# A change to a kernel

A Trainium2 kernel in raw Bass. Each change is traced through the code before it is run; then its result is given, and at the end why.

## The inputs

From the reference program:

~~~python
kernel_name = 'mk_conv_seq_d2_conv_nhwc512_r4_3c9ce2'
~~~

The reference program's inputs, by name, type and shape:

~~~text
x: float32 [4, 32, 32, 128]
L0_conv_attn_mask: float32 [16, 64, 64]
L0_conv_norm1_g: float32 [128]
L0_conv_norm1_b: float32 [128]
L0_conv_qkv_w: float32 [384, 128]
L0_conv_qkv_b: float32 [384]
L0_conv_proj_w: float32 [128, 128]
L0_conv_proj_b: float32 [128]
L0_conv_norm2_g: float32 [128]
L0_conv_norm2_b: float32 [128]
L0_conv_fc1_w: float32 [1024, 128]
L0_conv_fc1_b: float32 [1024]
L0_conv_fc2_w: float32 [128, 512]
L0_conv_fc2_b: float32 [128]
L1_conv_Wq: float32 [128, 16]
L1_conv_bq: float32 [16]
L1_conv_Wk: float32 [128, 16]
L1_conv_bk: float32 [16]
L1_conv_Wv: float32 [128, 128]
L1_conv_bv: float32 [128]
L1_conv_gamma: float32 [1]
~~~

## The kernel

This version passes the check below. Parts that the changes do not touch are left out, as marked.

~~~python
from contextlib import ExitStack
import concourse.bass as bass
import numpy as np
from concourse import mybir
F32 = mybir.dt.float32
F16 = mybir.dt.float16
BF16 = mybir.dt.bfloat16
ALU = mybir.AluOpType
ACT = mybir.ActivationFunctionType
AX = mybir.AxisListType
B, H, W, DIM = 4, 32, 32, 128
WIN, SHIFT = 8, 4
HEADS, HD = 16, 8
NWIN = (H // WIN) * (W // WIN)
WTOK = WIN * WIN
PAIRS = NWIN * B // 2
TOK = B * H * W
CHUNK = 512
CHUNKS = TOK // CHUNK
TPC = CHUNK // 128
HIDDEN = 4 * DIM
HBLK = HIDDEN // 128
# ... lines 23 to 26 left out
WSCALE = 64.0
MSCALE = 256.0
RSCALE = 1024.0
ROWS = 32
HP = HEADS // 2
MAXROW = 3 * HD
def at(start, size):
    return bass.ds(start, size)
def build(nc, t):
    ctx = ExitStack()
    with ctx:
        def sb(name, shape, dt=F32):
            return ctx.enter_context(nc.sbuf_tensor(name, shape, dt))
        def sem(name):
            return ctx.enter_context(nc.semaphore(name))
# ... lines 42 to 44 left out
        gains = sb("gains", [128, 4])
        w_scaled = sb("w_scaled", [128, 2 * HIDDEN])
# ... lines 47 to 51 left out
        ident = sb("ident", [128, 128])
        ident16 = sb("ident16", [128, 128], F16)
# ... lines 54 to 56 left out
        proj_w16 = sb("proj_w16", [128, 2, DIM], F16)
        proj_b = sb("proj_b", [128, DIM])
        fc1_w = sb("fc1_w", [128, 2 * HIDDEN])
        fc1_w16 = sb("fc1_w16", [128, 2, 2 * HIDDEN], F16)
        fc1_b = sb("fc1_b", [128, 2 * HBLK])
        fc1_bias = sb("fc1_bias", [128, 2 * HBLK])
        fc2_w = sb("fc2_w", [128, HBLK, DIM])
        fc2_ws = sb("fc2_ws", [128, HBLK, DIM])
        cols = sb("cols", [128, 4])
        fg_w = sb("fg_w", [128, 2, 64])
        fg_b = sb("fg_b", [64, 4])
# ... lines 68 to 80 stand in the diff
        q_rows = until_mlp.enter_context(nc.sbuf_tensor("q_rows", [128, 2, HEADS, ROWS], F16))
        k_rows = until_mlp.enter_context(nc.sbuf_tensor("k_rows", [128, 2, HEADS, ROWS], F16))
        k_t = until_mlp.enter_context(nc.sbuf_tensor("k_t", [128, 2, 4, 4, 128], F16))
        ps = ctx.enter_context(nc.psum_tensor("ps", [128, 8, 512], F32))
# ... lines 85 to 88 left out
        rest_loaded = sem("rest_loaded")
        x_loaded = [sem(f"x_loaded{c}") for c in range(CHUNKS)]
# ... lines 91 to 100 left out
        proj_w_lo = sem("proj_w_lo")
# ... lines 102 to 107 left out
        fc1_b_sum = sem("fc1_b_sum")
        fc1_b_ready = sem("fc1_b_ready")
        fc1_w_scaled = sem("fc1_w_scaled")
        fc1_w_hi = sem("fc1_w_hi")
        fc1_w_lo = sem("fc1_w_lo")
        fc2_w_ready = sem("fc2_w_ready")
# ... lines 114 to 144 left out
        rec_done = sem("rec_done")
        norm_done = sem("norm_done")
        def wait(eng, s, value):
# ... lines 148 to 153 stand in the diff
            stats = tmp("stats", [128, CHUNKS, TPC, 6])
            mv = tmp("mv", [128, CHUNKS, TPC, 2])
            veps = tmp("veps", [128, CHUNKS, TPC])
            rstd = tmp("rstd", [128, CHUNKS, TPC])
            nmean = tmp("nmean", [128, CHUNKS, TPC])
            nmr = tmp("nmr", [128, CHUNKS, TPC])
# ... lines 160 to 167 left out
            q_t = tmp("q_t", [128, 2, 4, 128], F16)
            q_t2 = tmp("q_t2", [128, 2, 4, 128], F16)
            mx = tmp("mx", [128, 2, HEADS])
            e_buf = tmp("e_buf", [128, 2, HEADS, WTOK])
# ... lines 172 to 178 stand in the diff
            t2_ps = ps[:, T2_BANK, 0:256].bitcast(F16).rearrange("p (c q) -> p c q", c=4)
            pv_ps = ps[:, PV_BANK, 0:HP * 4 * (HD + 1)].rearrange("p (h e r d) -> p h e r d", h=HP, e=2, r=2)
            FIRST, LAST = -2, PAIRS + 2
            LOOP_FROM, LOOP_TO = 4, PAIRS - 2
            EARLY = 3
            def nothing(c):
                pass
            def peeled(body, norm, low, turn, numbers):
                for n in numbers:
# ... lines 188 to 191 left out
                    if c < CHUNKS:
                        turn(c)
                    if c + 1 < CHUNKS:
# ... lines 195 to 210 stand in the diff
                for j in groups:
                    rows = slice(ROWS * j, ROWS * j + ROWS)
# ... lines 213 to 220 stand in the diff
                    sp.dma_start(x_all[:, TPC * c:TPC * c + TPC, :],
                                 t["x"][:, TPC * c:TPC * c + TPC, :]).then_inc(x_loaded[c], 16)
                for dst, name in REST:
                    sp.dma_start(dst[:], t[name]).then_inc(rest_loaded, 16)
            @block.tensor
            def _(pe):
                def ln_turn(c):
# ... lines 228 to 264 left out
                def turn(out, rows):
# ... lines 266 to 269 left out
                def body(n, it, u, parts):
# ... lines 271 to 275 left out
                    if valid(n, -2):
                        wait(pe, rope_done, n + 2)
                        pe.wait_ge(ln_ready, (n + 2) // TPC + 1 if isinstance(n, int) and n < LOOP_FROM else CHUNKS)
                        project(qkv_ps[:, 0:2 * DIM], n + 2, slice(0, 2 * DIM)).then_inc(qk_done, 1)
                    if valid(n, 0):
# ... lines 281 to 283 left out
                        scores(S_BANK, queries(q_t, u), keys(u), it, 0, parts).then_inc(s_done, 1)
                    if valid(n, 1):
                        wait(pe, q2_ready, n)
                        wait(pe, exp_done, n - 1)
                        scores(ST_BANK, keys(v), queries(q_t2, v), it if u else it - 1, 1, parts).then_inc(st_done, 1)
                    if valid(n, -1):
                        wait(pe, lo_done, n + 2)
                        wait(pe, kd_ready, n + 1)
                        wait(pe, ka_ready, n + 1)
# ... lines 293 to 299 stand in the diff
                        last.then_inc(fc1_b_sum, 1)
                    if valid(n, 3):
                        wait(pe, plo_done, n - 2)
                        wait(pe, norm_done, n - 3)
                        pe.wait_ge(ln_ready, CHUNKS)
# ... lines 305 to 311 left out
                    if valid(n, 1):
                        wait(pe, vlo_done, n - 1)
                        wait(pe, q2_ready, n)
                        project(v_ps, n - 1, slice(2 * DIM, 3 * DIM)).then_inc(v_done, 1)
                    if valid(n, 0):
                        wait(pe, mlo_done, n + 1)
                        wait(pe, q2_ready, n)
                        turn(t2_ps, q_rows[:, u]).then_inc(t2_done, 1)
                first_steps(pe, lambda n, it, u: body(n, it, u, 1), turn=ln_turn)
                pe.wait_ge(mask_hi, 1)
                pe.wait_ge(mask_known, 1)
# ... lines 323 to 331 stand in the diff
                    dve.memset(rows[:].bitcast(F32), 0.0).then_inc(rows_set, 1)
                dve.wait_ge(rows_set, 3)
                dve.memset(k_rows[:, :, :, MAXROW:MAXROW + 2], MSCALE).then_inc(rows_set, 1)
# ... lines 335 to 355 left out
                dve.tensor_scalar(gains[:], g1b1[:], WSCALE, None, ALU.mult).then_inc(gains_ready, 1)
# ... lines 357 to 381 left out
                def body(n, it, u):
# ... lines 383 to 391 left out
                    if valid(n, 0):
# ... lines 393 to 400 left out
                        dve.scalar_tensor_tensor(out=lo, in0=mx[:, u, :], scalar=-1.0 / MSCALE, in1=hi,
                                                 op0=ALU.mult, op1=ALU.subtract).then_inc(mlo_done, 1)
                    if valid(n, 2):
                        dve.wait_ge(vhi_done, n - 1)
                        for e in range(2):
                            rows = slice(64 * e, 64 * e + 64)
# ... lines 407 to 414 left out
                    if valid(n, 3):
                        i = n - 3
                        dve.wait_ge(pv_done, n - 2)
                        for r in range(2):
                            rows = slice(64 * r, 64 * r + 64)
# ... lines 420 to 422 left out
                        for r in range(2):
                            rows = slice(64 * r, 64 * r + 64)
                            last = dve.tensor_tensor(
                                a_all[rows, at(i, 1)].rearrange("p a e h d -> p h (a e) d"),
# ... lines 427 to 433 stand in the diff
                    act.dma_start(dst[:], t[name]).then_inc(const_loaded, 16)
                for dst, name in ((g1b1, "g1b1"), (qkv_w, "qkv_w"), (qkv_b, "qkv_b")):
                    act.dma_start(dst[:], t[name]).then_inc(qkv_loaded, 16)
                act.dma_start(mask_f[:], t["mask"]).then_inc(mask_loaded, 16)
# ... lines 438 to 441 left out
                def ln_hi_of(c):
# ... lines 443 to 447 left out
                def ln_turned_of(c):
                    act.wait_ge(ln_turned, c + 1)
                    copy(xn_all[:, TPC * c:TPC * c + TPC].rearrange("p t s q -> p (t s q)"),
                         ps[:, PV_BANK, :].bitcast(F16)).then_inc(ln_ready, 1)
# ... lines 452 to 474 left out
                def body(n, it, u):
# ... lines 476 to 487 left out
                    if valid(n, 1):
                        act.wait_ge(v_done, n)
                        wait(act, pv_done, n - 2)
                        for e in range(2):
                            rows = slice(64 * e, 64 * e + 64)
# ... lines 493 to 495 left out
                    if valid(n, -2):
# ... lines 497 to 499 left out
                        copy(k_rows[:, u].rearrange("p h (r d) -> p h r d", d=HD)[:, :, 0:3:2, :],
                             rot[:, u, 1].unsqueeze(2).broadcast_to([128, HEADS, 2, HD])).then_inc(hi_done, 1)
                    if valid(n, 1):
# ... lines 503 to 509 stand in the diff
                                                   (v_hi[0:64, :, :, 0, :, HD:HD + 1], WSCALE),
                                                   (v_hi[64:128, :, :, 1, :, HD:HD + 1], WSCALE))):
                    if k >= 1:
                        pool.wait_ge(v_set, k)
                    pool.memset(part, value).then_inc(v_set, 1)
                pool.wait_ge(v_set, 4)
                pool.wait_ge(const_loaded, 32)
                def ln_rstd_of(c):
                    pool.wait_ge(ln_stats, 2 * c + 2)
                    pool.tensor_tensor(veps[:, c, :], mv[:, c, :, 1], ln_const[:, 1, :], ALU.add).then_inc(ln_pool, 1)
                    pool.tensor_tensor(nmean[:, c, :], mv[:, c, :, 0], ln_const[:, 2, :], ALU.mult).then_inc(ln_pool, 1)
                    pool.wait_ge(ln_pool, 3 * c + 2)
                    pool.tensor_tensor(rstd[:, c, :], veps[:, c, :], ln_const[:, 0, :], ALU.pow).then_inc(ln_pool, 1)
                    pool.wait_ge(ln_pool, 3 * c + 3)
                    pool.tensor_tensor(nmr[:, c, :], nmean[:, c, :], rstd[:, c, :], ALU.mult).then_inc(ln_rstd, 1)
                def ln_lo_of(c):
# ... lines 526 to 541 left out
                def norm(c):
# ... lines 543 to 548 left out
                    if c + 1 == CHUNKS:
                        pool.wait_ge(proj_w_hi, 1)
                        pool.tensor_tensor(proj_w16[:, 1, :], proj_ws[:], proj_w16[:, 0, :], ALU.subtract)\
                            .then_inc(proj_w_lo, 1)
# ... lines 553 to 560 left out
                def body(n, it, u):
                    v = 1 - u
                    if valid(n, -1):
                        pool.wait_ge(hi_done, n + 2)
                        pool.tensor_tensor(q_rows[:, v, :, 16:24], rot[:, v, 0], q_rows[:, v, :, 0:8], ALU.subtract)
                        pool.memset(q_rows[:, v, :, MAXROW:MAXROW + 2], 0.0)
                        pool.tensor_tensor(k_rows[:, v, :, 8:16], rot[:, v, 1], k_rows[:, v, :, 0:8], ALU.subtract)\
                            .then_inc(lo_done, 1)
                    if valid(n, -2):
                        pool.wait_ge(rope_done, n + 3)
                        wait(pool, hi_done, n + 1)
                        pool.tensor_tensor(
                            rot[:, u].rearrange("p a h (s d) -> p (a h) s d", s=2),
                            ta[:, u].rearrange("p a h (s d) -> p (a h) s d", s=2),
                            tb[:, u].rearrange("p a h (s d) -> p (a h) s d", s=2)[:, :, ::-1, :], ALU.add)\
                            .then_inc(r_done, 1)
# ... lines 577 to 855 stand in the diff
        fg_ready = sem("fg_ready")
        v4_done = sem("v4_done")
        v4_ready = sem("v4_ready")
# ... lines 859 to 876 left out
        with ExitStack() as st:
            def tmp(name, shape, dt=F32):
                return st.enter_context(nc.sbuf_tensor(name, shape, dt))
# ... lines 880 to 899 left out
            def steps(eng, body):
                for b in range(-1, B):
                    body(b, b // 2, b % 2, b >= 0, b + 1 < B)
# ... lines 903 to 1066 left out
            def _(sp):
                for u in range(2):
                    sp.sem_inc(stored[u], 32)
                def body(b, half, u, cur, nxt):
                    if cur:
                        for k in range(2):
                            sp.wait_ge(o_ready, b * 2 + k + 1)
                            sp.dma_start(t["out"][at(b, 1), :, 512 * k:512 * k + 512].rearrange("a p n -> (a p) n"),
                                         ob[:, u, 512 * k:512 * k + 512]).then_inc(stored[u], 16)
                steps(sp, body)
                for u in range(2):
                    sp.wait_ge(stored[u], 32 * (B // 2 + 1))
# ... lines 1079 to 1083 left out
    rows = np.broadcast_to(ang[:, None, :], (WIN, WIN, d1)).reshape(WTOK, d1)
    cols = np.broadcast_to(ang[None, :, :], (WIN, WIN, d1)).reshape(WTOK, d1)
# ... lines 1086 to 1110 left out
    fc1_b = L0("fc1_b").reshape(2 * HBLK, 128).T
# ... lines 1112 to 1133 left out
        "fg_w": np.stack([np.tile(L1("Wq"), (1, 4)), np.tile(L1("Wk"), (1, 4))], 1),
        "fg_b": np.stack([np.tile(L1("bq"), 4), np.tile(L1("bk"), 4), lo_f, lo_g], 1),
# ... lines 1136 to 1150 left out
~~~

## The check

Each version is built for the chip and then run in the instruction-level simulator with its race detector on. The run must end, and the outputs must be finite and agree with the reference within bounds. A version can fail by a data race, a semaphore race, a deadlock, NaN or inf, wrong values, a read of memory that it has not written, or a refusal by the build. The simulator fills memory that was never written with NaN and refuses most reads of bytes that still belong to an earlier tile.

## Change 1, to the kernel above

~~~diff
--- before.py
+++ after.py
@@ -68,13 +68,29 @@
         wv = sb("wv", [128, DIM])
         ln_const = sb("ln_const", [128, 3, TPC])
         ones = sb("ones", [128, 128])
-        mask_f = sb("mask_f", [128, 2, NWIN, WTOK])
-        mask16 = sb("mask16", [128, 3, 2, NWIN, WTOK], BF16)
         mask_max = sb("mask_max", [128, 1])
         mask_any = sb("mask_any", [128, 1])
         x_all = sb("x_all", [128, PAIRS, DIM])
         a_all = sb("a_all", [128, PAIRS, 2, HP, HD])
+        ah = sb("ah", [128, 2, TPC, 128], F16)
+        al = sb("al", [128, 2, TPC, 128], F16)
+        a_t = sb("a_t", [128, 2, TPC, 2, 128], F16)
+        xb = sb("xb", [128, 2, TPC, DIM])
+        x1 = sb("x1", [128, 2, TPC, DIM])
+        stats2 = sb("stats2", [128, 2, TPC, 6])
+        mv2 = sb("mv2", [128, 2, TPC, 2])
+        veps2 = sb("veps2", [128, 2, TPC])
+        rstd2 = sb("rstd2", [128, 2, TPC])
+        nmean2 = sb("nmean2", [128, 2, TPC])
+        nmr2 = sb("nmr2", [128, 2, TPC])
+        yn = sb("yn", [128, 2, CHUNK])
+        yh = sb("yh", [128, 2, CHUNK], F16)
+        yl = sb("yl", [128, 2, CHUNK], F16)
+        y_t = sb("y_t", [128, 2, 2, CHUNK], F16)
+        wait_here = sb("wait_here", [128, 1])
         until_mlp = ExitStack()
+        mask_f = until_mlp.enter_context(nc.sbuf_tensor("mask_f", [128, 2, NWIN, WTOK], F32))
+        mask16 = until_mlp.enter_context(nc.sbuf_tensor("mask16", [128, 3, 2, NWIN, WTOK], BF16))
         xn_all = until_mlp.enter_context(nc.sbuf_tensor("xn_all", [128, PAIRS, 2, 128], F16))
         v_hi = until_mlp.enter_context(nc.sbuf_tensor("v_hi", [128, 2, HP, 2, 2, HD + 1], F16))
         v_lo = until_mlp.enter_context(nc.sbuf_tensor("v_lo", [128, 2, HP, 2, 2, HD + 1], F16))
@@ -148,6 +164,240 @@
             if not isinstance(value, int) or value > 0:
                 eng.wait_ge(s, value)
         block = ctx.enter_context(nc.Block())
+        REST = ((fc1_w, "fc1_w"), (fc1_b, "fc1_b"), (fc2_w, "fc2_w"), (ident, "ident"), (proj_b, "proj_b"),
+                (cols, "cols"), (fg_w, "fg_w"), (fg_b, "fg_b"), (wv, "wv"), (ones, "ones"))
+        REST_LOADS = 16 * len(REST)
+        a_hi = sem("a_hi")
+        a_lo = sem("a_lo")
+        a_turned = sem("a_turned")
+        at_ready = sem("at_ready")
+        xb_ready = sem("xb_ready")
+        prj_done = sem("prj_done")
+        x1_ready = sem("x1_ready")
+        l2_stats = sem("l2_stats")
+        l2_pool = sem("l2_pool")
+        l2_rstd = sem("l2_rstd")
+        l2_norm = sem("l2_norm")
+        l2_hi = sem("l2_hi")
+        l2_lo = sem("l2_lo")
+        l2_turned = sem("l2_turned")
+        l2_ready = sem("l2_ready")
+        gate_done = sem("gate_done")
+        up_done = sem("up_done")
+        silu_done = sem("silu_done")
+        h_done = sem("h_done")
+        h_used = sem("h_used")
+        mlp_done = sem("mlp_done")
+        x2_done = sem("x2_done")
+        pads_set = sem("pads_set")
+        AT_BANK, PRJ_BANK, YT_BANK, OUT_BANK = 0, 1, 2, 7
+        GATE_BANK, UP_BANK = (3, 5), (4, 6)
+        QKV_BANK = UP_BANK[0]
+        def in_range(c, lag):
+            return not isinstance(c, int) or 0 <= c - lag < CHUNKS
+        def mlp_pool(pool):
+            def body(c, u):
+                v = 1 - u
+                if in_range(c, 0):
+                    pool.wait_ge(l2_stats, c * 2 + 2)
+                    wait(pool, l2_norm, c - 1)
+                    pool.tensor_tensor(veps2[:, u, :], mv2[:, u, :, 1], ln_const[:, 1, :], ALU.add).then_inc(l2_pool, 1)
+                    pool.tensor_tensor(nmean2[:, u, :], mv2[:, u, :, 0], ln_const[:, 2, :], ALU.mult).then_inc(l2_pool, 1)
+                    pool.wait_ge(l2_pool, c * 3 + 2)
+                    pool.tensor_tensor(rstd2[:, u, :], veps2[:, u, :], ln_const[:, 0, :], ALU.pow).then_inc(l2_pool, 1)
+                    pool.wait_ge(l2_pool, c * 3 + 3)
+                    pool.tensor_tensor(nmr2[:, u, :], nmean2[:, u, :], rstd2[:, u, :], ALU.mult).then_inc(l2_rstd, 1)
+                if in_range(c, -1):
+                    pool.wait_ge(a_hi, c + 2)
+                    wait(pool, a_turned, c)
+                    pool.tensor_tensor(al[:, v].rearrange("p t d -> p (t d)"),
+                                       a_all[:, at(c * TPC + TPC, TPC)].rearrange("p t e h d -> p (t e h d)"),
+                                       ah[:, v].rearrange("p t d -> p (t d)"), ALU.subtract).then_inc(a_lo, 1)
+                if in_range(c, 0):
+                    pool.wait_ge(l2_hi, c + 1)
+                    wait(pool, l2_turned, c - 1)
+                    pool.tensor_tensor(yl[:, u, :], yn[:, u, :], yh[:, u, :], ALU.subtract).then_inc(l2_lo, 1)
+                if in_range(c, -1):
+                    pool.wait_ge(rest_loaded, REST_LOADS)
+                    wait(pool, x1_ready, c)
+                    pool.tensor_tensor(xb[:, v], x_all[:, at(c * TPC + TPC, TPC)],
+                                       proj_b[:].unsqueeze(1).broadcast_to([128, TPC, DIM]), ALU.add).then_inc(xb_ready, 1)
+            def weights():
+                pool.wait_ge(fc1_w_hi, 1)
+                pool.tensor_tensor(fc1_w16[:, 1, :], w_scaled[:], fc1_w16[:, 0, :], ALU.subtract).then_inc(fc1_w_lo, 1)
+            def pads():
+                pool.wait_ge(xb_ready, 3)
+                for k, (rows, value) in enumerate(((f_rows[64:128], 0.0), (g_rows[64:128], 0.0), (mh[:], 0.0),
+                                                   (g_rows[64:65], MSCALE), (g_rows[96:97], 1.0))):
+                    wait(pool, pads_set, k)
+                    pool.memset(rows, value).then_inc(pads_set, 1)
+                pool.wait_ge(pads_set, 5)
+            return body, weights, pads
+        def mlp_pe(pe):
+            def fc1(b, v, k):
+                if k == 0:
+                    pe.wait_ge(l2_ready, b + 1)
+                for block_, bank, done, used in ((HBLK + k, GATE_BANK[k % 2], gate_done, silu_done),
+                                                 (k, UP_BANK[k % 2], up_done, h_done)):
+                    wait(pe, used, b * HBLK + k - 1)
+                    for n, (ws, ys) in enumerate(((0, 0), (1, 0), (0, 1))):
+                        last = pe.matmul(ps[:, bank, :], fc1_w16[:, ws, 128 * block_:128 * block_ + 128],
+                                         y_t[:, v, ys, :], start=(n == 0), stop=(n == 2))
+                    last.then_inc(done, 1)
+            def fc2(b, k):
+                if k == 0:
+                    wait(pe, x2_done, b)
+                pe.wait_ge(h_done, b * HBLK + k + 1)
+                pe.matmul(ps[:, OUT_BANK, :], fc2_ws[:, k, :], hid[:, k % 2, :], start=(k == 0), stop=False,
+                          skip_group_check=True).then_inc(h_used, 1)
+            def body(c, u):
+                v = 1 - u
+                if in_range(c, 0):
+                    pe.wait_ge(at_ready, c + 1)
+                    wait(pe, x1_ready, c)
+                    for k in range(TPC):
+                        for n, (xs, ws) in enumerate(((0, 0), (0, 1), (1, 0))):
+                            last = pe.matmul(ps[:, PRJ_BANK, 128 * k:128 * k + 128], a_t[:, u, k, xs, :],
+                                             proj_w16[:, ws, :], start=(k == 0 and n == 0), stop=(n == 2),
+                                             skip_group_check=True)
+                    last.then_inc(prj_done, 1)
+                if in_range(c, 1):
+                    for k in range(HBLK):
+                        fc1(c - 1, v, k)
+                        if 1 <= k < HBLK - 1:
+                            fc2(c - 1, k - 1)
+                if in_range(c, -1):
+                    pe.wait_ge(a_lo, c + 2)
+                    wait(pe, at_ready, c + 1)
+                if in_range(c, 1):
+                    fc2(c - 1, HBLK - 2)
+                if in_range(c, -1):
+                    out = ps[:, AT_BANK, :].bitcast(F16).rearrange("p (t s q) -> p t s q", t=TPC, s=2)
+                    for s, src in enumerate((ah, al)):
+                        for k in range(TPC):
+                            for e in range(2):
+                                for r in range(2):
+                                    rows = slice(64 * r, 64 * r + 64)
+                                    last = pe.transpose(out[rows, k, s, 64 * e:64 * e + 64],
+                                                        src[rows, v, k, 64 * e:64 * e + 64], ident16[rows, rows])
+                    last.then_inc(a_turned, 1)
+                if in_range(c, 0):
+                    pe.wait_ge(l2_lo, c + 1)
+                    wait(pe, l2_ready, c)
+                    out = ps[:, YT_BANK, :].bitcast(F16).rearrange("p (s t q) -> p s t q", s=2, t=TPC)
+                    for s, src in enumerate((yh, yl)):
+                        for k in range(TPC):
+                            last = pe.transpose(out[:, s, k, :], src[:, u, 128 * k:128 * k + 128], ident16[:])
+                    last.then_inc(l2_turned, 1)
+                if in_range(c, 1):
+                    fc2(c - 1, HBLK - 1)
+                    for k in range(TPC):
+                        last = pe.matmul(ps[:, OUT_BANK, 128 * k:128 * k + 128], x1[:, v, k, :], ident[:],
+                                         start=False, stop=True, skip_group_check=True)
+                    last.then_inc(mlp_done, 1)
+            def weights():
+                pass
+            return body, weights
+        def mlp_dve(dve):
+            def hidden(b, k):
+                dve.wait_ge(up_done, b * HBLK + k + 1)
+                dve.wait_ge(silu_done, b * HBLK + k + 1)
+                wait(dve, h_used, b * HBLK + k - 1)
+                dve.scalar_tensor_tensor(out=hid[:, k % 2, :], in0=ps[:, UP_BANK[k % 2], :],
+                                         scalar=fc1_bias[:, k:k + 1], in1=sg[:, k % 2, :], op0=ALU.add,
+                                         op1=ALU.mult).then_inc(h_done, 1)
+            def body(c, u):
+                v = 1 - u
+                if in_range(c, 0):
+                    dve.wait_ge(prj_done, c + 1)
+                    dve.wait_ge(xb_ready, c + 1)
+                    wait(dve, mlp_done, c - 1)
+                    dve.scalar_tensor_tensor(out=x1[:, u].rearrange("p t q -> p (t q)"), in0=ps[:, PRJ_BANK, :],
+                                             scalar=1.0 / WSCALE, in1=xb[:, u].rearrange("p t q -> p (t q)"),
+                                             op0=ALU.mult, op1=ALU.add).then_inc(x1_ready, 1)
+                    dve.wait_ge(x1_ready, c + 1)
+                    wait(dve, l2_rstd, c - 1)
+                    for k in range(TPC):
+                        last = dve.bn_stats(stats2[:, u, k, :], x1[:, u, k, :])
+                    last.then_inc(l2_stats, 1)
+                if in_range(c, 1):
+                    hidden(c - 1, 0)
+                if in_range(c, 0):
+                    dve.wait_ge(l2_stats, c * 2 + 1)
+                    dve.memset(wait_here[:], 0.0)
+                    for k in range(TPC):
+                        last = dve.bn_aggr(mv2[:, u, k, :], stats2[:, u, k, :])
+                    last.then_inc(l2_stats, 1)
+                if in_range(c, 1):
+                    hidden(c - 1, 1)
+                if in_range(c, 0):
+                    dve.wait_ge(l2_rstd, c + 1)
+                    wait(dve, l2_lo, c - 1)
+                    for k in range(TPC):
+                        last = dve.tensor_scalar(yn[:, u, 128 * k:128 * k + 128], x1[:, u, k, :],
+                                                 rstd2[:, u, k:k + 1], nmr2[:, u, k:k + 1], ALU.mult, ALU.add)
+                    last.then_inc(l2_norm, 1)
+                if in_range(c, 1):
+                    hidden(c - 1, 2)
+                    hidden(c - 1, 3)
+                if in_range(c, -1):
+                    dve.wait_ge(a_turned, c + 2)
+                    wait(dve, prj_done, c)
+                    dve.tensor_copy(a_t[:, v].rearrange("p t s q -> p (t s q)"), ps[:, AT_BANK, :].bitcast(F16))\
+                        .then_inc(at_ready, 1)
+                if in_range(c, 0):
+                    dve.wait_ge(l2_turned, c + 1)
+                    dve.tensor_copy(y_t[:, u].rearrange("p s q -> p (s q)"), ps[:, YT_BANK, :].bitcast(F16))\
+                        .then_inc(l2_ready, 1)
+            def weights():
+                dve.wait_ge(rest_loaded, REST_LOADS)
+                dve.wait_ge(fc1_b_sum, 1)
+                dve.tensor_tensor(fc1_bias[:], ps[:, QKV_BANK, 0:2 * HBLK], fc1_b[:], ALU.add).then_inc(fc1_b_ready, 1)
+                dve.wait_ge(fc1_b_ready, 1)
+                dve.tensor_scalar(fc1_bias[:, 0:HBLK], fc1_bias[:, 0:HBLK], WSCALE, None, ALU.mult)\
+                    .then_inc(fc1_b_ready, 1)
+            return body, weights
+        def mlp_act(act):
+            def gate(b, k):
+                act.wait_ge(gate_done, b * HBLK + k + 1)
+                wait(act, h_done, b * HBLK + k - 1)
+                act.activation(sg[:, k % 2, :], ps[:, GATE_BANK[k % 2], :], ACT.Silu,
+                               bias=fc1_bias[:, HBLK + k:HBLK + k + 1], scale=1.0 / WSCALE).then_inc(silu_done, 1)
+            def body(c, u):
+                v = 1 - u
+                if in_range(c, 2):
+                    act.wait_ge(mlp_done, c - 1)
+                    act.activation(x2_all[:, :, at(c * 2 - 4, 2), :],
+                                   ps[:, OUT_BANK, :].rearrange("p (w b q) -> p b w q", w=2, b=B),
+                                   ACT.Identity, bias=cols[:, 0:1], scale=1.0).then_inc(x2_done, 1)
+                if in_range(c, 1):
+                    gate(c - 1, 0)
+                    gate(c - 1, 1)
+                if in_range(c, -1):
+                    act.wait_ge(norm_done, min(c * TPC + 2 * TPC, PAIRS) if isinstance(c, int) else PAIRS)
+                    wait(act, a_turned, c)
+                    wait(act, a_lo, c)
+                    act.activation(ah[:, v].rearrange("p t d -> p (t d)"),
+                                   a_all[:, at(c * TPC + TPC, TPC)].rearrange("p t e h d -> p (t e h d)"), ACT.Copy)\
+                        .then_inc(a_hi, 1)
+                if in_range(c, 1):
+                    gate(c - 1, 2)
+                if in_range(c, 0):
+                    act.wait_ge(l2_norm, c + 1)
+                    wait(act, l2_turned, c - 1)
+                    act.activation(yh[:, u, :], yn[:, u, :], ACT.Copy).then_inc(l2_hi, 1)
+                if in_range(c, 1):
+                    gate(c - 1, 3)
+            def weights():
+                act.wait_ge(rest_loaded, REST_LOADS)
+                act.activation(w_scaled[:], fc1_w[:], ACT.Identity, bias=0.0, scale=gains[:, 2:3])\
+                    .then_inc(fc1_w_scaled, 1)
+                act.wait_ge(fc1_w_scaled, 1)
+                act.wait_ge(fc1_b_ready, 2)
+                act.activation(fc1_w16[:, 0, :], w_scaled[:], ACT.Copy).then_inc(fc1_w_hi, 1)
+                act.activation(fc2_ws[:].rearrange("p k d -> p (k d)"), fc2_w[:].rearrange("p k d -> p (k d)"), ACT.Copy,
+                               scale=1.0 / WSCALE).then_inc(fc2_w_ready, 1)
+            return body, weights
         with ExitStack() as st:
             def tmp(name, shape, dt=F32):
                 return st.enter_context(nc.sbuf_tensor(name, shape, dt))
@@ -172,7 +422,7 @@
             p_hi = tmp("p_hi", [128, 2, HEADS, WTOK], F16)
             p_lo = tmp("p_lo", [128, 2, HEADS, WTOK], F16)
             rec = tmp("rec", [128, 2, HP, 2])
-            S_BANK, ST_BANK, QKV_BANK, T1_BANK, T2_BANK, PV_BANK = 0, 2, 4, 5, 6, 7
+            S_BANK, ST_BANK, T1_BANK, T2_BANK, PV_BANK = 0, 2, 5, 6, 7
             qkv_ps = ps[:, QKV_BANK, :]
             v_ps = ps[:, T2_BANK, 256:256 + DIM]
             t1_ps = ps[:, T1_BANK, :].bitcast(F16).rearrange("p (a c q) -> p a c q", a=2, c=4)
@@ -195,16 +445,21 @@
                         norm(c + 1)
             def first_steps(eng, body, norm=nothing, low=nothing, turn=nothing):
                 peeled(body, norm, low, turn, range(FIRST, 0))
-            def other_steps(eng, body, norm=nothing, low=nothing, turn=nothing):
+            def other_steps(eng, body, mlp, norm=nothing, low=nothing, turn=nothing):
                 peeled(body, norm, low, turn, range(0, LOOP_FROM))
                 with eng.Fori(LOOP_FROM // 2, LOOP_TO // 2) as it:
                     for u in range(2):
                         body(it * 2 + u, it, u)
                 for n in range(LOOP_TO, LAST + 1):
                     body(n, n // 2, n % 2)
-            def steps(eng, body, **parts):
+                    if n == PAIRS:
+                        mlp[0](-1, 1)
+                    if n == PAIRS + 1:
+                        mlp[1]()
+                        mlp[0](0, 0)
+            def steps(eng, body, mlp, **parts):
                 first_steps(eng, body, **parts)
-                other_steps(eng, body, **parts)
+                other_steps(eng, body, mlp, **parts)
             def valid(n, lag):
                 return not isinstance(n, int) or 0 <= n - lag < PAIRS
             def turned_keys(copy, u, groups):
@@ -213,8 +468,6 @@
                     last = copy(k_t[rows, u, j], t1_ps[rows, 1])
                 return last
             ATTN = ((sel33, "sel33"), (rope, "rope"), (identb, "identb"), (proj_w, "proj_w"))
-            REST = ((fc1_w, "fc1_w"), (fc1_b, "fc1_b"), (fc2_w, "fc2_w"), (ident, "ident"), (proj_b, "proj_b"),
-                    (cols, "cols"), (fg_w, "fg_w"), (fg_b, "fg_b"), (wv, "wv"), (ones, "ones"))
             @block.sync
             def _(sp):
                 for c in range(CHUNKS):
@@ -293,7 +546,7 @@
                         turn(t1_ps[:, 0], q_rows[:, v])
                         turn(t1_ps[:, 1], k_rows[:, v]).then_inc(t1_done, 1)
                     if isinstance(n, int) and n == PAIRS + 1:
-                        pe.wait_ge(rest_loaded, 16 * len(REST))
+                        pe.wait_ge(rest_loaded, REST_LOADS)
                         for k in range(2 * HBLK):
                             last = pe.matmul(qkv_ps[:, k:k + 1], fc1_w[:, 128 * k:128 * k + 128], g1b1[:, 3:4],
                                              start=True, stop=True)
@@ -323,9 +576,9 @@
                 rest = pe.value_load(mask_any[0:1, 0:1].bitcast(mybir.dt.int32))
                 with pe.If(rest > 0):
                     pe.wait_ge(mask_lo, 1)
-                    other_steps(pe, lambda n, it, u: body(n, it, u, 3), turn=ln_turn)
+                    other_steps(pe, lambda n, it, u: body(n, it, u, 3), mlp_pe(pe), turn=ln_turn)
                 with pe.If(rest < 1):
-                    other_steps(pe, lambda n, it, u: body(n, it, u, 1), turn=ln_turn)
+                    other_steps(pe, lambda n, it, u: body(n, it, u, 1), mlp_pe(pe), turn=ln_turn)
             @block.vector
             def _(dve):
                 for rows in (k_t, q_rows, k_rows):
@@ -427,7 +680,7 @@
                                 pv_ps[rows, :, :, r, 0:HD],
                                 rec[rows, v].unsqueeze(3).broadcast_to([64, HP, 2, HD]), ALU.mult)
                         last.then_inc(norm_done, 1)
-                steps(dve, body, norm=norm)
+                steps(dve, body, mlp_dve(dve), norm=norm)
             @block.scalar
             def _(act):
                 for dst, name in ((ln_const, "ln_const"), (ident16, "ident16")):
@@ -503,7 +756,7 @@
                         act.wait_ge(exp_done, n)
                         wait(act, pv_done, n - 2)
                         copy(p_hi[:, v], e_buf[:, v]).then_inc(phi_done, 1)
-                steps(act, body, norm=ln_hi_of, turn=ln_turned_of)
+                steps(act, body, mlp_act(act), norm=ln_hi_of, turn=ln_turned_of)
             @block.gpsimd
             def _(pool):
                 for k, (part, value) in enumerate(((v_hi[:], 0.0), (v_lo[:], 0.0),
@@ -577,279 +830,40 @@
                     if valid(n, 2):
                         pool.wait_ge(phi_done, n - 1)
                         pool.tensor_tensor(p_lo[:, u], e_buf[:, u], p_hi[:, u], ALU.subtract).then_inc(plo_done, 1)
-                steps(pool, body, norm=norm, low=ln_lo_of)
+                steps(pool, body, mlp_pool(pool), norm=norm, low=ln_lo_of)
         until_mlp.close()
         x2_all = sb("x2_all", [128, B, NWIN, WTOK])
+        sg = sb("sg", [128, 2, CHUNK])
+        hid = sb("hid", [128, 2, CHUNK])
         f_rows = sb("f_rows", [128, 2, NB], F16)
         g_rows = sb("g_rows", [128, 2, NB], F16)
         mh = sb("mh", [128, BT, 64], F16)
-        pads_set = sem("pads_set")
-        a_hi = sem("a_hi")
-        a_lo = sem("a_lo")
-        a_turned = sem("a_turned")
-        at_ready = sem("at_ready")
-        xb_ready = sem("xb_ready")
-        prj_done = sem("prj_done")
-        x1_ready = sem("x1_ready")
-        l2_stats = sem("l2_stats")
-        l2_pool = sem("l2_pool")
-        l2_rstd = sem("l2_rstd")
-        l2_norm = sem("l2_norm")
-        l2_hi = sem("l2_hi")
-        l2_lo = sem("l2_lo")
-        l2_turned = sem("l2_turned")
-        l2_ready = sem("l2_ready")
-        gate_done = sem("gate_done")
-        up_done = sem("up_done")
-        silu_done = sem("silu_done")
-        h_done = sem("h_done")
-        h_used = sem("h_used")
-        mlp_done = sem("mlp_done")
-        x2_done = sem("x2_done")
-        with ExitStack() as st:
-            def tmp(name, shape, dt=F32):
-                return st.enter_context(nc.sbuf_tensor(name, shape, dt))
-            ah = tmp("ah", [128, 2, TPC, 128], F16)
-            al = tmp("al", [128, 2, TPC, 128], F16)
-            a_t = tmp("a_t", [128, 2, TPC, 2, 128], F16)
-            xb = tmp("xb", [128, 2, TPC, DIM])
-            x1 = tmp("x1", [128, 2, TPC, DIM])
-            stats = tmp("stats2", [128, 2, TPC, 6])
-            mv = tmp("mv2", [128, 2, TPC, 2])
-            veps = tmp("veps2", [128, 2, TPC])
-            rstd = tmp("rstd2", [128, 2, TPC])
-            nmean = tmp("nmean2", [128, 2, TPC])
-            nmr = tmp("nmr2", [128, 2, TPC])
-            yn = tmp("yn", [128, 2, CHUNK])
-            yh = tmp("yh", [128, 2, CHUNK], F16)
-            yl = tmp("yl", [128, 2, CHUNK], F16)
-            y_t = tmp("y_t", [128, 2, 2, CHUNK], F16)
-            sg = tmp("sg", [128, 2, CHUNK])
-            hid = tmp("hid", [128, 2, CHUNK])
-            wait_here = tmp("wait_here", [128, 1])
-            AT_BANK, PRJ_BANK, YT_BANK, OUT_BANK = 0, 1, 2, 7
-            GATE_BANK, UP_BANK = (3, 5), (4, 6)
-            def steps(eng, body, weights=lambda: None, pads=lambda: None):
-                body(-1, 1)
-                weights()
-                for c in range(0, 2):
-                    body(c, c % 2)
-                pads()
-                with eng.Fori(1, CHUNKS // 2 - 1) as it:
-                    for u in range(2):
-                        body(it * 2 + u, u)
-                for c in range(CHUNKS - 2, CHUNKS + 2):
-                    body(c, c % 2)
-            def valid(c, lag):
-                return not isinstance(c, int) or 0 <= c - lag < CHUNKS
-            @block.gpsimd
-            def _(pool):
-                pool.wait_ge(norm_done, PAIRS)
-                def body(c, u):
-                    v = 1 - u
-                    if valid(c, 0):
-                        pool.wait_ge(l2_stats, c * 2 + 2)
-                        wait(pool, l2_norm, c - 1)
-                        pool.tensor_tensor(veps[:, u, :], mv[:, u, :, 1], ln_const[:, 1, :], ALU.add).then_inc(l2_pool, 1)
-                        pool.tensor_tensor(nmean[:, u, :], mv[:, u, :, 0], ln_const[:, 2, :], ALU.mult).then_inc(l2_pool, 1)
-                        pool.wait_ge(l2_pool, c * 3 + 2)
-                        pool.tensor_tensor(rstd[:, u, :], veps[:, u, :], ln_const[:, 0, :], ALU.pow).then_inc(l2_pool, 1)
-                        pool.wait_ge(l2_pool, c * 3 + 3)
-                        pool.tensor_tensor(nmr[:, u, :], nmean[:, u, :], rstd[:, u, :], ALU.mult).then_inc(l2_rstd, 1)
-                    if valid(c, -1):
-                        pool.wait_ge(a_hi, c + 2)
-                        wait(pool, a_turned, c)
-                        pool.tensor_tensor(al[:, v].rearrange("p t d -> p (t d)"),
-                                           a_all[:, at(c * TPC + TPC, TPC)].rearrange("p t e h d -> p (t e h d)"),
-                                           ah[:, v].rearrange("p t d -> p (t d)"), ALU.subtract).then_inc(a_lo, 1)
-                    if valid(c, 0):
-                        pool.wait_ge(l2_hi, c + 1)
-                        wait(pool, l2_turned, c - 1)
-                        pool.tensor_tensor(yl[:, u, :], yn[:, u, :], yh[:, u, :], ALU.subtract).then_inc(l2_lo, 1)
-                    if valid(c, -1):
-                        wait(pool, x1_ready, c)
-                        pool.tensor_tensor(xb[:, v], x_all[:, at(c * TPC + TPC, TPC)],
-                                           proj_b[:].unsqueeze(1).broadcast_to([128, TPC, DIM]), ALU.add).then_inc(xb_ready, 1)
-                def weights():
-                    pool.wait_ge(fc1_w_hi, 1)
-                    pool.tensor_tensor(fc1_w16[:, 1, :], w_scaled[:], fc1_w16[:, 0, :], ALU.subtract).then_inc(fc1_w_lo, 1)
-                def pads():
-                    pool.wait_ge(xb_ready, 3)
-                    for k, (rows, value) in enumerate(((f_rows[64:128], 0.0), (g_rows[64:128], 0.0), (mh[:], 0.0),
-                                                       (g_rows[64:65], MSCALE), (g_rows[96:97], 1.0))):
-                        wait(pool, pads_set, k)
-                        pool.memset(rows, value).then_inc(pads_set, 1)
-                    pool.wait_ge(pads_set, 5)
-                steps(pool, body, weights, pads)
-            @block.tensor
-            def _(pe):
-                pe.wait_ge(norm_done, PAIRS)
-                pe.wait_ge(proj_w_lo, 1)
-                def fc1(b, v, k):
-                    if k == 0:
-                        pe.wait_ge(l2_ready, b + 1)
-                    for block_, bank, done, used in ((HBLK + k, GATE_BANK[k % 2], gate_done, silu_done),
-                                                     (k, UP_BANK[k % 2], up_done, h_done)):
-                        wait(pe, used, b * HBLK + k - 1)
-                        for n, (ws, ys) in enumerate(((0, 0), (1, 0), (0, 1))):
-                            last = pe.matmul(ps[:, bank, :], fc1_w16[:, ws, 128 * block_:128 * block_ + 128],
-                                             y_t[:, v, ys, :], start=(n == 0), stop=(n == 2))
-                        last.then_inc(done, 1)
-                def fc2(b, k):
-                    if k == 0:
-                        wait(pe, x2_done, b)
-                    pe.wait_ge(h_done, b * HBLK + k + 1)
-                    pe.matmul(ps[:, OUT_BANK, :], fc2_ws[:, k, :], hid[:, k % 2, :], start=(k == 0), stop=False,
-                              skip_group_check=True).then_inc(h_used, 1)
-                def body(c, u):
-                    v = 1 - u
-                    if valid(c, 0):
-                        pe.wait_ge(at_ready, c + 1)
-                        wait(pe, x1_ready, c)
-                        for k in range(TPC):
-                            for n, (xs, ws) in enumerate(((0, 0), (0, 1), (1, 0))):
-                                last = pe.matmul(ps[:, PRJ_BANK, 128 * k:128 * k + 128], a_t[:, u, k, xs, :],
-                                                 proj_w16[:, ws, :], start=(k == 0 and n == 0), stop=(n == 2),
-                                                 skip_group_check=True)
-                        last.then_inc(prj_done, 1)
-                    if valid(c, 1):
-                        for k in range(HBLK):
-                            fc1(c - 1, v, k)
-                            if 1 <= k < HBLK - 1:
-                                fc2(c - 1, k - 1)
-                    if valid(c, -1):
-                        pe.wait_ge(a_lo, c + 2)
-                        wait(pe, at_ready, c + 1)
-                    if valid(c, 1):
-                        fc2(c - 1, HBLK - 2)
-                    if valid(c, -1):
-                        out = ps[:, AT_BANK, :].bitcast(F16).rearrange("p (t s q) -> p t s q", t=TPC, s=2)
-                        for s, src in enumerate((ah, al)):
-                            for k in range(TPC):
-                                for e in range(2):
-                                    for r in range(2):
-                                        rows = slice(64 * r, 64 * r + 64)
-                                        last = pe.transpose(out[rows, k, s, 64 * e:64 * e + 64],
-                                                            src[rows, v, k, 64 * e:64 * e + 64], ident16[rows, rows])
-                        last.then_inc(a_turned, 1)
-                    if valid(c, 0):
-                        pe.wait_ge(l2_lo, c + 1)
-                        wait(pe, l2_ready, c)
-                        out = ps[:, YT_BANK, :].bitcast(F16).rearrange("p (s t q) -> p s t q", s=2, t=TPC)
-                        for s, src in enumerate((yh, yl)):
-                            for k in range(TPC):
-                                last = pe.transpose(out[:, s, k, :], src[:, u, 128 * k:128 * k + 128], ident16[:])
-                        last.then_inc(l2_turned, 1)
-                    if valid(c, 1):
-                        fc2(c - 1, HBLK - 1)
-                        for k in range(TPC):
-                            last = pe.matmul(ps[:, OUT_BANK, 128 * k:128 * k + 128], x1[:, v, k, :], ident[:],
-                                             start=False, stop=True, skip_group_check=True)
-                        last.then_inc(mlp_done, 1)
-                def weights():
-                    pe.wait_ge(fc1_w_lo, 1)
-                    pe.wait_ge(fc2_w_ready, 1)
-                steps(pe, body, weights)
-            @block.vector
-            def _(dve):
-                def hidden(b, k):
-                    dve.wait_ge(up_done, b * HBLK + k + 1)
-                    dve.wait_ge(silu_done, b * HBLK + k + 1)
-                    wait(dve, h_used, b * HBLK + k - 1)
-                    dve.scalar_tensor_tensor(out=hid[:, k % 2, :], in0=ps[:, UP_BANK[k % 2], :],
-                                             scalar=fc1_bias[:, k:k + 1], in1=sg[:, k % 2, :], op0=ALU.add,
-                                             op1=ALU.mult).then_inc(h_done, 1)
-                def body(c, u):
-                    v = 1 - u
-                    if valid(c, 0):
-                        dve.wait_ge(prj_done, c + 1)
-                        dve.wait_ge(xb_ready, c + 1)
-                        wait(dve, mlp_done, c - 1)
-                        dve.scalar_tensor_tensor(out=x1[:, u].rearrange("p t q -> p (t q)"), in0=ps[:, PRJ_BANK, :],
-                                                 scalar=1.0 / WSCALE, in1=xb[:, u].rearrange("p t q -> p (t q)"),
-                                                 op0=ALU.mult, op1=ALU.add).then_inc(x1_ready, 1)
-                        dve.wait_ge(x1_ready, c + 1)
-                        wait(dve, l2_rstd, c - 1)
-                        for k in range(TPC):
-                            last = dve.bn_stats(stats[:, u, k, :], x1[:, u, k, :])
-                        last.then_inc(l2_stats, 1)
-                    if valid(c, 1):
-                        hidden(c - 1, 0)
-                    if valid(c, 0):
-                        dve.wait_ge(l2_stats, c * 2 + 1)
-                        dve.memset(wait_here[:], 0.0)
-                        for k in range(TPC):
-                            last = dve.bn_aggr(mv[:, u, k, :], stats[:, u, k, :])
-                        last.then_inc(l2_stats, 1)
-                    if valid(c, 1):
-                        hidden(c - 1, 1)
-                    if valid(c, 0):
-                        dve.wait_ge(l2_rstd, c + 1)
-                        wait(dve, l2_lo, c - 1)
-                        for k in range(TPC):
-                            last = dve.tensor_scalar(yn[:, u, 128 * k:128 * k + 128], x1[:, u, k, :],
-                                                     rstd[:, u, k:k + 1], nmr[:, u, k:k + 1], ALU.mult, ALU.add)
-                        last.then_inc(l2_norm, 1)
-                    if valid(c, 1):
-                        hidden(c - 1, 2)
-                        hidden(c - 1, 3)
-                    if valid(c, -1):
-                        dve.wait_ge(a_turned, c + 2)
-                        wait(dve, prj_done, c)
-                        dve.tensor_copy(a_t[:, v].rearrange("p t s q -> p (t s q)"), ps[:, AT_BANK, :].bitcast(F16))\
-                            .then_inc(at_ready, 1)
-                    if valid(c, 0):
-                        dve.wait_ge(l2_turned, c + 1)
-                        dve.tensor_copy(y_t[:, u].rearrange("p s q -> p (s q)"), ps[:, YT_BANK, :].bitcast(F16))\
-                            .then_inc(l2_ready, 1)
-                def weights():
-                    dve.wait_ge(fc1_b_sum, 1)
-                    dve.tensor_tensor(fc1_bias[:], ps[:, QKV_BANK, 0:2 * HBLK], fc1_b[:], ALU.add).then_inc(fc1_b_ready, 1)
-                    dve.wait_ge(fc1_b_ready, 1)
-                    dve.tensor_scalar(fc1_bias[:, 0:HBLK], fc1_bias[:, 0:HBLK], WSCALE, None, ALU.mult)\
-                        .then_inc(fc1_b_ready, 1)
-                steps(dve, body, weights)
-            @block.scalar
-            def _(act):
-                act.wait_ge(norm_done, PAIRS)
-                def gate(b, k):
-                    act.wait_ge(gate_done, b * HBLK + k + 1)
-                    wait(act, h_done, b * HBLK + k - 1)
-                    act.activation(sg[:, k % 2, :], ps[:, GATE_BANK[k % 2], :], ACT.Silu,
-                                   bias=fc1_bias[:, HBLK + k:HBLK + k + 1], scale=1.0 / WSCALE).then_inc(silu_done, 1)
-                def body(c, u):
-                    v = 1 - u
-                    if valid(c, 2):
-                        act.wait_ge(mlp_done, c - 1)
-                        act.activation(x2_all[:, :, at(c * 2 - 4, 2), :],
-                                       ps[:, OUT_BANK, :].rearrange("p (w b q) -> p b w q", w=2, b=B),
-                                       ACT.Identity, bias=cols[:, 0:1], scale=1.0).then_inc(x2_done, 1)
-                    if valid(c, 1):
-                        gate(c - 1, 0)
-                        gate(c - 1, 1)
-                    if valid(c, -1):
-                        wait(act, a_turned, c)
-                        wait(act, a_lo, c)
-                        act.activation(ah[:, v].rearrange("p t d -> p (t d)"),
-                                       a_all[:, at(c * TPC + TPC, TPC)].rearrange("p t e h d -> p (t e h d)"), ACT.Copy)\
-                            .then_inc(a_hi, 1)
-                    if valid(c, 1):
-                        gate(c - 1, 2)
-                    if valid(c, 0):
-                        act.wait_ge(l2_norm, c + 1)
-                        wait(act, l2_turned, c - 1)
-                        act.activation(yh[:, u, :], yn[:, u, :], ACT.Copy).then_inc(l2_hi, 1)
-                    if valid(c, 1):
-                        gate(c - 1, 3)
-                def weights():
-                    act.activation(w_scaled[:], fc1_w[:], ACT.Identity, bias=0.0, scale=gains[:, 2:3])\
-                        .then_inc(fc1_w_scaled, 1)
-                    act.wait_ge(fc1_w_scaled, 1)
-                    act.wait_ge(fc1_b_ready, 2)
-                    act.activation(fc1_w16[:, 0, :], w_scaled[:], ACT.Copy).then_inc(fc1_w_hi, 1)
-                    act.activation(fc2_ws[:].rearrange("p k d -> p (k d)"), fc2_w[:].rearrange("p k d -> p (k d)"), ACT.Copy,
-                                   scale=1.0 / WSCALE).then_inc(fc2_w_ready, 1)
-                steps(act, body, weights)
+        def mlp_steps(eng, body, pads=lambda: None):
+            body(1, 1)
+            pads()
+            with eng.Fori(1, CHUNKS // 2 - 1) as it:
+                for u in range(2):
+                    body(it * 2 + u, u)
+            for c in range(CHUNKS - 2, CHUNKS + 2):
+                body(c, c % 2)
+        @block.gpsimd
+        def _(pool):
+            body, weights, pads = mlp_pool(pool)
+            mlp_steps(pool, body, pads)
+        @block.tensor
+        def _(pe):
+            body, weights = mlp_pe(pe)
+            pe.wait_ge(fc1_w_lo, 1)
+            pe.wait_ge(fc2_w_ready, 1)
+            mlp_steps(pe, body)
+        @block.vector
+        def _(dve):
+            body, weights = mlp_dve(dve)
+            mlp_steps(dve, body)
+        @block.scalar
+        def _(act):
+            body, weights = mlp_act(act)
+            mlp_steps(act, body)
         xg_done = sem("xg_done")
         fg_done = sem("fg_done")
         fg_hi = sem("fg_hi")
~~~

### Trace

1. Hunks in order.
   - Buffers: `mask_f` and `mask16` move into `until_mlp`. `ah`, `al`, `a_t`, `xb`, `x1`, the `*2` statistics, `yn`, `yh`, `yl`, `y_t` and `wait_here` become persistent.
   - The MLP semaphores, the banks (AT 0, PRJ 1, YT 2, GATE 3/5, UP 4/6, OUT 7), `in_range` and the `mlp_*` builders move ahead of attention. Act gains a chunk-wise `norm_done` wait. `rest_loaded` waits are added on pool, dve and act.
   - `QKV_BANK` becomes `UP_BANK[0]` = 4.
   - `other_steps` calls `mlp[0](-1, 1)` after n = 32, and `mlp[1]()` and `mlp[0](0, 0)` after n = 33.
   - `REST` moves and pe uses `REST_LOADS`. The PE `If` branches and the vector, scalar and gpsimd blocks pass their `mlp_*` tuples.
   - The old MLP blocks go. `sg` and `hid` are allocated after `until_mlp.close()`. `mlp_steps` runs c = 1, then 2..5 in the loop, then 6..9.

2. Python. PAIRS = 32, CHUNKS = 8, TPC = 4, LAST = 34. `sg`, `hid`, `x2_all` and `f_rows` are assigned after the attention blocks. Does an early call touch them? c = -1 and c = 0 fail `in_range(c, 1)` and `in_range(c, 2)`, and `pads` is not called there. No unbound name is used. The chunk sequence -1, 0, 1, 2..5, 6..9 is the old one.

3. Removed waits: `norm_done` >= 32 on four engines, and `proj_w_lo` >= 1 on pe. Replacement on act: `min(c * TPC + 2 * TPC, PAIRS)` gives 4 at c = -1, 8 at c = 0, 12 at c = 1, and 32 in the loop and at 6. Chunk c+1 reads pairs up to 4(c+2)-1, so 4 covers pairs 0..3 and 8 covers 0..7. Pool reads `a_all` only after `a_hi`, so it inherits this.

4. Does pe read `proj_w16[:, 1]` before it exists? PE body(0) waits `at_ready` >= 1. That comes from dve after `a_turned` 1, from pe after `a_lo` 1, from the pool subtraction at n = 32. Pool wrote `proj_w16[:, 1, :]` in `norm` for the last chunk, among its peeled steps. Each Q7 core finishes its share of the earlier instruction before the later one, and completion needs all eight, so the later `a_lo` covers the earlier write. Its half 0 was waited for by `pool.wait_ge(proj_w_hi, 1)`. Ordered.

5. Other loads. Pool `xb` reads `proj_b` after `rest_loaded` >= 160, the full sum of ten DMAs. It reads `x_all` after the pool's `ln_stats` waits, derived by dve from the loaded x. Dve reads `fc1_b` after 160, act reads `fc1_w`, `fc2_w` and `cols` after 160, and pe passed 160 at n = 33 before `ident` is used. `gains` was written by dve long before `norm_done` 4, on which act waits.

6. Bank 0 and bank 1 (S): the last scores are for pair 31 at n = 31. Does a reader remain when pe transposes into bank 0 at n = 32? PE body(32) has `wait(pe, q2_ready, n)` = 32, and q2 of pair 31 depends on `mlo_done`, hence on the max of S. The lines that read S are left out, but `q2_ready` is the same guard that lets the row maxima feed the second scores. PRJ (bank 1) comes later still. In chunk terms, AT is rewritten at c = 0 only after `at_ready` >= 1.

7. Banks 2 and 3 (ST): pair 31 is written at n = 32 and read by act's exp. YT writes bank 2 at n = 33 after `l2_lo` 1, from `l2_hi` 1, from act, which had passed `act.wait_ge(exp_done, n)` with n = 32. That closes bank 2. Bank 3 is first used by fc1 in body(1), later.

8. Bank 4: at n = 33 pe writes the bias sums and dve reads them in `weights`. PE first writes bank 4 again in fc1 for c = 1, after `l2_ready` >= 1, which dve raises after that read; `fc1_w_lo` also follows `fc1_b_ready` 2. Bank 6 holds v of pair 31. Act's read precedes `vhi_done`, and dve's read is in its body(33), before the same `l2_ready`. Bank 5 had its last turn at n = 30, consumed before the scores at n = 31.

9. Bank 7: PE PV for pair 31 is at n = 34, and dve normalises it at n = 34. `fc2(0, 0)` waits `h_done` >= 1, raised by `hidden(0, 0)`, which dve issues after its n = 34 step. FIFO order on VectorE and the completion of a later instruction cover the read.

10. Deadlock at n = 32. Act needs `norm_done` 4, sets `a_hi` 1; pool sets `a_lo` 1 and `xb_ready` 1; pe sets `a_turned` 1; dve sets `at_ready` 1. PE body(32) needs `vlo_done` 31 from dve body(32), `plo_done` 30 and `norm_done` 29, all from attention steps at or before 32. No engine's body(32) needs an MLP result.

11. n = 33. PE issues the bias sums, then PV of pair 30 with `plo_done` 31 (pool n = 32) and `norm_done` 30 (dve n = 32). Dve body needs `pv_done` 31 and `vhi_done` 32, available. Weights: dve, then act (`fc1_b_ready` 2), then pool (`fc1_w_hi`). Body(0): `prj_done` 1, `x1_ready` 1, `l2_stats` 2, `l2_rstd` 1, `l2_norm` 1, `l2_hi` 1, `l2_lo` 1. Beside it `a_hi` 2, `a_lo` 2, `a_turned` 2, `at_ready` 2, then `l2_turned` 1, `l2_ready` 1. Acyclic.

12. n = 34. PE needs `plo_done` 32 (pool body(33), which precedes the pool weights) and `norm_done` 31 (dve body(33)). Both come. Dve needs `pv_done` 32. Then c = 1: act's 12 is met.

13. Reused SBUF. `until_mlp` starts with `mask_f` 8192 B, `mask16` 12288 B, `xn_all` 16384 B. `x2_all` (16384 B) covers `mask_f` and part of `mask16`, `sg` ends at 20480 within `mask16`, `hid` takes the first 4096 B of `xn_all`. `sg` is written after `gate_done` 1, `hid` after `up_done` 1, both after every PE attention matmul. The pads are set after pool's body(1), which waited `l2_stats` >= 4, raised after dve saw `pv_done` 32. So PV's operands are already consumed. The early LN, `ah` and `x1` buffers no longer alias anything.

14. Space. The new persistent MLP set is 7 x 4096... recount: `ah`, `al`, `yh`, `yl` are 2048 each, `a_t`, `xb`, `x1`, `yn`, `y_t` are 4096 each, total 28672 B plus under 400 B. During attention the printed buffers sum to roughly 150 to 160 KiB under about 208 KiB. In the last stage growth is about 29 + 8 KiB, its `tmp` lines are left out, so that total cannot be formed.

15. PE in two `If` branches: only one executes, each raising the same counts. Operands are unchanged in dtype and memory, and pool touches no PSUM.

16. Weighing: every removed wait has a replacement chain and each aliased bank or byte is ordered. The riskiest new access is the transpose into bank 2 while attention drains, closed by `act.wait_ge(exp_done, n)` at 32 ahead of `l2_hi`. What is left is the unseen last-stage space. The forecast is a pass.

Verdict before the run: it passes the check (chance of passing: 84 in 100).

### Result

The version passed the check.

## Why change 1 passed

A near version failed with a data race:

~~~text
RaceCondition: Single-core race (core 0)
READ(fc1_w) without proper synchronization with prior op WRITE(fc1_w) that updates rest_loaded to 16, but this READ only waited on rest_loaded >= 0. The prior op is SDMA packets on HWDGE queue of SP (qSPDynamicHW) engines 0,1,2,3,4,5,6,7,8,9,10,11,12,13,14,15 (#8 on engine 0).
Prior Instruction I-60 :  SP DMACopy out=[dt.float32@fc1_w_set:[[1024, 128], [1, 1024]]] in=[dt.float32@in_fc1_w_set:[[1024, 128], [1, 1024]]] queue=qSPDynamicHW mode=Copy oob_is_err=True cce_op=AluOpType.bypass single_packet=False ant_dge_precooked=True  update:S[rest_loaded]+=16
[cut]
~~~

From that version to this one:

~~~diff
--- before.py
+++ after.py
@@ -165,4 +165,7 @@
                 eng.wait_ge(s, value)
         block = ctx.enter_context(nc.Block())
+        REST = ((fc1_w, "fc1_w"), (fc1_b, "fc1_b"), (fc2_w, "fc2_w"), (ident, "ident"), (proj_b, "proj_b"),
+                (cols, "cols"), (fg_w, "fg_w"), (fg_b, "fg_b"), (wv, "wv"), (ones, "ones"))
+        REST_LOADS = 16 * len(REST)
         a_hi = sem("a_hi")
         a_lo = sem("a_lo")
@@ -216,4 +219,5 @@
                     pool.tensor_tensor(yl[:, u, :], yn[:, u, :], yh[:, u, :], ALU.subtract).then_inc(l2_lo, 1)
                 if in_range(c, -1):
+                    pool.wait_ge(rest_loaded, REST_LOADS)
                     wait(pool, x1_ready, c)
                     pool.tensor_tensor(xb[:, v], x_all[:, at(c * TPC + TPC, TPC)],
@@ -347,4 +351,5 @@
                         .then_inc(l2_ready, 1)
             def weights():
+                dve.wait_ge(rest_loaded, REST_LOADS)
                 dve.wait_ge(fc1_b_sum, 1)
                 dve.tensor_tensor(fc1_bias[:], ps[:, QKV_BANK, 0:2 * HBLK], fc1_b[:], ALU.add).then_inc(fc1_b_ready, 1)
@@ -385,4 +390,5 @@
                     gate(c - 1, 3)
             def weights():
+                act.wait_ge(rest_loaded, REST_LOADS)
                 act.activation(w_scaled[:], fc1_w[:], ACT.Identity, bias=0.0, scale=gains[:, 2:3])\
                     .then_inc(fc1_w_scaled, 1)
@@ -463,6 +469,4 @@
                 return last
             ATTN = ((sel33, "sel33"), (rope, "rope"), (identb, "identb"), (proj_w, "proj_w"))
-            REST = ((fc1_w, "fc1_w"), (fc1_b, "fc1_b"), (fc2_w, "fc2_w"), (ident, "ident"), (proj_b, "proj_b"),
-                    (cols, "cols"), (fg_w, "fg_w"), (fg_b, "fg_b"), (wv, "wv"), (ones, "ones"))
             @block.sync
             def _(sp):
@@ -543,5 +547,5 @@
                         turn(t1_ps[:, 1], k_rows[:, v]).then_inc(t1_done, 1)
                     if isinstance(n, int) and n == PAIRS + 1:
-                        pe.wait_ge(rest_loaded, 16 * len(REST))
+                        pe.wait_ge(rest_loaded, REST_LOADS)
                         for k in range(2 * HBLK):
                             last = pe.matmul(qkv_ps[:, k:k + 1], fc1_w[:, 128 * k:128 * k + 128], g1b1[:, 3:4],
~~~

The easiest break was the late loads. In the old kernel act began its MLP after `act.wait_ge(norm_done, PAIRS)`. PE waits for all of `rest_loaded` at n = 33, before the last PV products, so `norm_done` 32 implied that `fc1_w`, `fc2_w` and the rest had landed.

The change lets act start with `norm_done` 4 and 8, which carry no such promise. In the passing version `act.wait_ge(rest_loaded, REST_LOADS)` stands before act's read of `fc1_w`, and pool has the same wait before reading `proj_b`; `REST_LOADS` is 16 x 10 = 160.

The near version lacks these. Its message reports a READ of `fc1_w` that "only waited on rest_loaded >= 0" against SP's DMA write. The reader is cut off; likely it is act's `activation(w_scaled[:], fc1_w[:], ...)`, since PE already waited. Pool's unguarded `proj_b` read there was exposed too, but no run shows it. Dve was likely covered through `fc1_b_sum`.

The deciding rule comes from the message and the DMA page of the Trainium skill: a wait for the full completion increment (for the full sum, where several DMAs with no wait between them raise one semaphore) orders a reader after the DMA, and a wait for less of it does not.

On a chip. No chip run of this version is shown, and a pass in the simulator leaves that open.

The trace in hindsight. The forecast was right. Step 5 decided it, by matching each early reader of a late load with the 160 wait, though it does not say that the removed `norm_done` wait had carried that order.

Step 3 is false: "`norm_done` >= 32 on four engines"; three had it (pool, pe, act), and the old dve block had none. Step 14 is false: "growth is about 29 + 8 KiB"; moving `mask_f` and `mask16` out frees 20480 B, so last-stage growth is 29060 + 8192 - 20480 = 16772 B.

Steps 4, 6, 7, 8 and 10 rest partly on left-out lines. The pass settles the space doubt of step 14 for the build.

To carry over. When a late wait on a compute semaphore is loosened so that a stage starts early, list the DMA loads which that wait covered through another engine, and check that each early reader now waits for their full count, itself or through another engine.
